# A change to a kernel

A Trainium2 kernel in Tile. Each change is traced through the code before it is run; then its result is given, and at the end why.

## The reference

~~~python
import numpy as np
import jax
import jax.numpy as jnp
def _softmax(x, axis=-1):
    return jax.nn.softmax(x, axis=axis)
def _gelu(x):
    return jax.nn.gelu(x, approximate=True)
def _silu(x):
    return jax.nn.silu(x)
def _sigmoid(x):
    return jax.nn.sigmoid(x)
def _layernorm(x, axis=-1, eps=1e-5):
    m = jnp.mean(x, axis=axis, keepdims=True)
    v = jnp.var(x, axis=axis, keepdims=True)
    return (x - m) / jnp.sqrt(v + eps)
def _scatter_add(tgt, idx, src, axis=0):
    return tgt.at[idx].add(src)
def _segment_sum(src, seg, n):
    return jax.ops.segment_sum(src, seg, n)
kernel_name = 'mk_rec_standalone_d1_rec_c7bc2d'
def setup_inputs(seed: int = 0):
    np.random.seed(seed)
    _w = jnp.asarray
    def _rec_inputs():
        import jax
        import jax.numpy as jnp
        _rk = jax.random.key(seed)
        r_xi = -0.00246261 + 1.0015 * jax.random.normal(jax.random.fold_in(_rk, 1), (1024, 39, 16), jnp.float32)
        r_xj = -0.00224831 + 0.998178 * jax.random.normal(jax.random.fold_in(_rk, 2), (1024, 39, 16), jnp.float32)
        return r_xi, r_xj
    r_xi, r_xj = _rec_inputs()
    def _L0_rec_setup():
        import jax, jax.numpy as jnp
        import numpy as np
        B, F0, F1, E, C = (256, 39, 39, 16, 1)
        _ROWS, _COLS = np.tril_indices(F1, k=-1)
        I = _ROWS.shape[0]
        BN_EPS = 1e-05
        key = jax.random.key(seed)
        k1, k2, k3 = jax.random.split(key, 3)
        xi = jax.random.normal(k1, (B, F0, E), dtype=jnp.float32)
        xj = jax.random.normal(k2, (B, F1, E), dtype=jnp.float32)
        bound = float(np.sqrt(6.0 / (E + E)))
        W = jax.random.uniform(k3, (C, E, E), dtype=jnp.float32, minval=-bound, maxval=bound)
        gamma = jnp.ones((I,), dtype=jnp.float32)
        beta = jnp.zeros((I,), dtype=jnp.float32)
        return {'xi': xi, 'xj': xj, 'W': W, 'gamma': gamma, 'beta': beta}
    _L0_rec_all = _L0_rec_setup()
    _L0_rec_in = {k: v for k, v in _L0_rec_all.items() if k in ('W', 'gamma', 'beta', )}
    del _L0_rec_all
    return {
        "r_xi": r_xi,
        "r_xj": r_xj,
        "L0_rec_W": _L0_rec_in["W"],
        "L0_rec_gamma": _L0_rec_in["gamma"],
        "L0_rec_beta": _L0_rec_in["beta"],
    }
def reference(r_xi, r_xj, L0_rec_W, L0_rec_gamma, L0_rec_beta):
    import jax
    import jax.numpy as jnp
    def _L0_rec_ref(xi, xj, W, gamma, beta):
        import jax, jax.numpy as jnp
        import numpy as np
        B, F0, F1, E, C = (256, 39, 39, 16, 1)
        _ROWS, _COLS = np.tril_indices(F1, k=-1)
        I = _ROWS.shape[0]
        BN_EPS = 1e-05
        rows = jnp.asarray(_ROWS)
        cols = jnp.asarray(_COLS)
        cross = xj[:, rows, :, None] * xi[:, cols, None, :]
        mean = jnp.mean(cross, axis=(0, 2, 3), keepdims=True)
        var = jnp.mean(jnp.square(cross - mean), axis=(0, 2, 3), keepdims=True)
        normed = (cross - mean) * jax.lax.rsqrt(var + BN_EPS)
        normed = normed * gamma[None, :, None, None] + beta[None, :, None, None]
        out = normed[:, :, None, :, :] * W[None, None, :, :, :]
        return jnp.transpose(out, (0, 2, 1, 3, 4))
    y = _L0_rec_ref(r_xi, r_xj, L0_rec_W, L0_rec_gamma, L0_rec_beta)
    return y
~~~

## The kernel

This version passes the check below.

~~~python
from contextlib import ExitStack
import concourse.bass as bass
import concourse.tile as tile
from concourse import mybir
from concourse._compat import with_exitstack
F32 = mybir.dt.float32
AF = mybir.ActivationFunctionType
ALU = mybir.AluOpType
AX = mybir.AxisListType
BN_EPS = 1e-5
T = 2
ONE, LONG, WHOLE = 30, 33, 36
FIRST_PIECES = (
    (0, 1, 3, 6, 10, 14, 19), (0, 4, 9, 14, 19), (0, 4, 11, 19), (0, 9, 19), (0, 10, 20), (0, 9, 18), (0, 10, 20), (0, 9, 18)
)
POOL_I, POOL_I_LONG, POOL_I_FIRST = 4, 5, (6, 6, 5)
POOL_SHARE, POOL_PAIRS_LONG, POOL_PAIRS_FIRST = 0.13, 8, 3
LOADS = (1, 2, 3, 4, 6, 8)
SHORT, OWN = 4, 2
OUTER, POOL_I_BESIDE = 7, 3
ROW_GROUPS = (
    (19, 20, 0, None), (20, 21, 1, None), (18, 19, 1, 2), (38, 39, 1, 8), (34, 38, 1, 9), (1, 5, 1, 10), (29, 34, 2, 36),
    (5, 10, 2, 37), (25, 29, 3, 76), (10, 14, 3, 77), (21, 25, 4, 108), (14, 18, 4, 109),
)
SHORT_GROUP = 5
@with_exitstack
def tile_pair_outer_batchnorm(
    ctx: ExitStack,
    tc: tile.TileContext,
    xi: bass.AP,
    xj: bass.AP,
    w: bass.AP,
    gamma: bass.AP,
    beta: bass.AP,
    out: bass.AP,
):
    nc = tc.nc
    P = nc.NUM_PARTITIONS
    NB, F, E = xi.shape
    NT = NB // P
    EE = E * E
    NP = F * (F - 1) // 2
    first = [r * (r - 1) // 2 for r in range(F)]
    half = T * (F - 1)
    mid = (F - 1) // 2
    tiles = [(mid, t0, t0 // T * half // 2) for t0 in range(0, NT, T)]
    slot = 0
    for r in (mid + 1, *range(F - 1, mid + 1, -1)):
        for t0 in range(0, NT, T):
            tiles.append((r, t0, slot * half))
            if r < F - 1:
                tiles.append((F - 1 - r, t0, slot * half + T * r))
            slot ^= 1
    RAW = 1
    cpool = ctx.enter_context(tc.tile_pool(name="cpool", bufs=1))
    scaled_short = ctx.enter_context(tc.tile_pool(name="scaled_short", bufs=1))
    scaled = ctx.enter_context(tc.tile_pool(name="scaled", bufs=2))
    psp = ctx.enter_context(tc.tile_pool(name="ps", bufs=1, space=bass.MemoryType.PSUM))
    xi_sb = cpool.tile([P, NT, F, E], F32, name="xi_sb")
    xj_sb = cpool.tile([P, NT, F, E], F32, name="xj_sb")
    w_sb = cpool.tile([P, 1, EE], F32, name="w_sb")
    st_sb = cpool.tile([P, 2, NP], F32, name="st_sb")
    s_sb = st_sb[:, 0:1].unsqueeze(3)
    t_sb = st_sb[:, 1]
    y_sb = cpool.tile([P, 2 * half, EE], F32, name="y_sb")
    w_dve = psp.tile([P, 1, EE], F32, name="w_dve")
    xi_v = xi.rearrange("(p t) f e -> p t f e", t=NT)
    xj_v = xj.rearrange("(p t) f e -> p t f e", t=NT)
    out_v = out.rearrange("(p t) o n i j -> p t (o n i j)", t=NT)
    flat = y_sb.rearrange("p n e -> p (n e)")
    place = {"dev": half * EE, "rest": (half + half // 2) * EE}
    stop = {"dev": (half + half // 2) * EE, "rest": 2 * half * EE}
    def scratch(part, parts, *shape):
        size = 1
        for n in shape:
            size *= n
        at = place[part]
        place[part] = at + size
        assert place[part] <= stop[part]
        ap = flat[0:parts, at : at + size]
        if len(shape) == 2:
            ap = ap.rearrange("p (a b) -> p a b", b=shape[1])
        elif len(shape) == 3:
            ap = ap.rearrange("p (a b c) -> p a b c", b=shape[1], c=shape[2])
        return ap
    G = F - 1
    devs = [scratch("dev", P, T, G, E) for _ in range(7)]
    ones = scratch("rest", P, P)
    pick = scratch("rest", G, G, P)
    total = scratch("rest", P, NT, 2 * G)
    fa = scratch("rest", P, NT, 2 * G)
    fb = scratch("rest", P, NT, 2 * G + 1)
    shift = scratch("rest", P, 2, G)
    shift_r = scratch("rest", G, 1)
    g1 = scratch("rest", G, 2 * G + 1)
    u_u, u_2 = (scratch("rest", G, 1) for _ in range(2))
    k, q1, q2, q3, uv, uv_2, v_half, mixed, low, mean, rstd, inv = (scratch("rest", G, G) for _ in range(12))
    stq = scratch("rest", G, 2, G)
    banks = [psp.tile([P, 512], F32, name=f"ps{n}") for n in range(7)]
    ps_s, ps_c, ps_g = banks[0], banks[1], banks[2:5]
    xj_short = ps_c.rearrange("p (t r i) -> p t r i", t=NT, i=E)
    ps_st = banks[5:7] + ps_g
    stt = nc.vector.scalar_tensor_tensor
    def view(n):
        r, _, u = tiles[n]
        return y_sb[:, u : u + T * r, :].rearrange("p (t n) e -> p t n e", t=T)
    def product(n, engine, t, i, src):
        r, t0, _ = tiles[n]
        y = view(n).rearrange("p t n (i j) -> p t n i j", j=E)[:, t, :, i, :]
        scale = xj_sb[:, t0 + t, r, i : i + 1]
        if engine is nc.scalar:
            nc.scalar.activation(y, src, AF.Copy, scale=scale)
        else:
            engine.tensor_scalar(y, src, scale, 1.0, ALU.mult, ALU.mult)
    def raw_products(n, engine, steps):
        r, t0, _ = tiles[n]
        for step in steps:
            t, i = divmod(step, E)
            yield lambda t=t, i=i: product(n, engine, t, i, xi_sb[:, t0 + t, 0:r, :])
    def emit(work, count):
        for _, step in zip(range(count), work):
            step()
    xs_of = {}
    def scale_xi(n):
        r, t0, _ = tiles[n]
        if r <= SHORT:
            return
        n0 = first[r]
        xs = scaled.tile([P, T, r, E], F32, tag="xs", name=f"xs_{r}_{t0}")
        nc.gpsimd.tensor_tensor(
            xs,
            xi_sb[:, t0 : t0 + T, 0:r, :],
            s_sb[:, :, n0 : n0 + r, :].to_broadcast([P, T, r, E]),
            ALU.mult,
        )
        xs_of[n] = xs
    def products(n):
        r, t0, _ = tiles[n]
        if r <= SHORT:
            xs = scaled_short.tile([P, T, r, E], F32, tag="xs_short", name=f"xs_{r}_{t0}")
            nc.vector.tensor_tensor(
                xs,
                xi_sb[:, t0 : t0 + T, 0:r, :],
                s_short[:, first[r] : first[r] + r]
                .unsqueeze(1)
                .unsqueeze(3)
                .to_broadcast([P, T, r, E]),
                ALU.mult,
            )
            for t in range(T):
                nc.vector.tensor_tensor(
                    view(n)[:, t].rearrange("p n (i j) -> p n i j", j=E),
                    xs[:, t].unsqueeze(2).to_broadcast([P, r, E, E]),
                    xj_short[:, t0 + t, r - 1 : r, :].unsqueeze(3).to_broadcast([P, r, E, E]),
                    ALU.mult,
                )
            return
        xs = xs_of.pop(n)
        if r <= OUTER:
            for t in range(T):
                nc.gpsimd.tensor_tensor(
                    view(n)[:, t].rearrange("p n (i j) -> p n i j", j=E),
                    xs[:, t].unsqueeze(2).to_broadcast([P, r, E, E]),
                    xj_sb[:, t0 + t, r : r + 1, :].unsqueeze(3).to_broadcast([P, r, E, E]),
                    ALU.mult,
                )
            return
        if n < 3:
            split = E - POOL_I_FIRST[n]
        elif r > LONG:
            split = E - POOL_I_LONG
        else:
            split = E - (POOL_I_BESIDE if SHORT < F - 1 - r <= OUTER else POOL_I)
        for t in range(T):
            for i in range(E):
                product(n, nc.scalar if i < split else nc.gpsimd, t, i, xs[:, t])
    def store(n, c0, c1, t_from=0, t_to=T):
        r, t0, _ = tiles[n]
        n0 = first[r]
        whole = n >= len(FIRST_PIECES) and r <= WHOLE
        step = 1 if r > mid and (whole or c1 == r) else t_to - t_from
        for t in range(t_from, t_to, step):
            if whole and step == 1 and t == t_to - 1:
                if c1 < r:
                    continue
                c0 = 0
            nc.sync.dma_start(
                out_v[:, t0 + t : t0 + t + step, (n0 + c0) * EE : (n0 + c1) * EE],
                view(n)[:, t : t + step, c0:c1, :].rearrange("p t n e -> p t (n e)"),
            )
    def affine(n, pairs, engines=(nc.scalar, nc.gpsimd)):
        r = tiles[n][0]
        y = view(n)
        for c in pairs:
            s_c = st_sb[:, 0, first[r] + c : first[r] + c + 1]
            t_c = t_sb[:, first[r] + c : first[r] + c + 1]
            engine = engines[c % len(engines)]
            if engine is nc.scalar:
                nc.scalar.activation(y[:, :, c, :], y[:, :, c, :], AF.Identity, bias=t_c, scale=s_c)
            else:
                engine.tensor_scalar(y[:, :, c, :], y[:, :, c, :], s_c, t_c, ALU.mult, ALU.add)
    def weigh(n):
        y = view(n)
        for c0, c1 in zip(bounds(n), bounds(n)[1:]):
            affine(n, range(c0, min(c1, OWN)), (nc.vector,))
            nc.vector.tensor_tensor(
                y[:, :, c0:c1, :],
                y[:, :, c0:c1, :],
                w_dve.unsqueeze(1).to_broadcast([P, T, c1 - c0, EE]),
                ALU.mult,
            )
            store(n, c0, c1)
    def bounds(n):
        if n < len(FIRST_PIECES):
            return FIRST_PIECES[n]
        r = tiles[n][0]
        if r <= ONE:
            return 0, r
        return 0, r // 2 + max(0, (WHOLE + 1 - r) * 3 // 2), r
    def finish(n):
        r = tiles[n][0]
        n0 = first[r]
        y = view(n)
        long = r > LONG
        p1 = r // 2 if long else r
        if long:
            share = POOL_PAIRS_LONG
        elif RAW < n < 10:
            share = POOL_PAIRS_FIRST
        else:
            share = int(r * POOL_SHARE + 0.5) if r > SHORT else 0
        p0 = p1 - share
        step = POOL_PAIRS_LONG // 2 if long else r
        for c0 in range(p0, p1, step):
            c1 = min(c0 + step, p1)
            for c in range(c0, c1):
                t_c = t_sb[:, n0 + c : n0 + c + 1]
                if long:
                    nc.scalar.activation(y[:, :, c, :], y[:, :, c, :], AF.Identity, bias=t_c)
                else:
                    nc.gpsimd.tensor_scalar(
                        y[:, :, c, :], y[:, :, c, :], t_c, 1.0, ALU.add, ALU.mult
                    )
            nc.gpsimd.tensor_tensor(
                y[:, :, c0:c1, :],
                y[:, :, c0:c1, :],
                w_sb.unsqueeze(1).to_broadcast([P, T, c1 - c0, EE]),
                ALU.mult,
            )
        size = 1 if n == RAW else T
        for t in range(0, T, size):
            for c0, c1 in zip(bounds(n), bounds(n)[1:]):
                for c in [*range(c0, min(c1, p0)), *range(max(c0, p1), c1)]:
                    stt(
                        y[:, t : t + size, c, :],
                        y[:, t : t + size, c, :],
                        t_sb[:, n0 + c : n0 + c + 1],
                        w_dve.to_broadcast([P, size, EE]),
                        ALU.add,
                        ALU.mult,
                    )
                store(n, c0, c1, t, t + size)
    with tc.manual_schedule():
        nc.gpsimd.memset(ones, 1.0)
        nc.sync.dma_start(xi_sb[:, 0, 0 : F // 2], xi_v[:, 0, 0 : F // 2])
        nc.scalar.dma_start(xi_sb[:, 0, F // 2 : F], xi_v[:, 0, F // 2 : F])
        nc.sync.dma_start(xj_sb[:, 0], xj_v[:, 0])
        def load(engine, to, source, t0, t1):
            engine.dma_start(to[:, t0:t1], source[:, t0:t1])
        for t0, t1 in zip(LOADS, LOADS[1:-2]):
            load(nc.sync, xj_sb, xj_v, t0, t1)
            load(nc.scalar, xi_sb, xi_v, t0, t1)
        nc.scalar.activation(shift_r, ones[0:G, 0:1], AF.Sqrt)
        load(nc.sync, xj_sb, xj_v, *LOADS[-3:-1])
        nc.gpsimd.memset(fb[:, :, 2 * G : 2 * G + 1], 1.0 / NB)
        nc.gpsimd.affine_select(
            out=pick, in_=ones[0:G, :].unsqueeze(1).to_broadcast([G, G, P]),
            compare_op=ALU.is_equal, fill=0.0, base=0,
            pattern=[[-1, G], [0, P]], channel_multiplier=1,
        )
        k_s = 1.0 / (P * E)
        sources = (xj_sb[:, :, 1:F], xi_sb[:, :, 0:G])
        def part(x):
            return slice(x * G, (x + 1) * G)
        def sums(t0, t1, xs=(1, 0)):
            for x in xs:
                nc.vector.tensor_reduce(
                    total[:, t0:t1, part(x)], sources[x][:, t0:t1], AX.X, ALU.add
                )
        steps = ((0, 1), (0, 0), (2, 1), (4, 1), (6, 1), (2, 0), (4, 0), (6, 0))
        def deviation(n):
            t0, x = steps[n]
            nc.gpsimd.tensor_tensor(
                devs[n % 7],
                sources[x][:, t0 : t0 + T],
                shift[:, x : x + 1, :].unsqueeze(3).to_broadcast([P, T, G, E]),
                ALU.subtract,
            )
        def square(n):
            _, x = steps[n]
            scale = 0.25 / NB**0.5 if x else 0.25
            nc.scalar.activation(devs[n % 7], devs[n % 7], AF.Square, scale=scale)
        def moments(n, t0, t1):
            first_t, x = steps[n]
            to = fb if x else fa
            nc.vector.tensor_reduce(
                to[:, t0:t1, G : 2 * G], devs[n % 7][:, t0 - first_t : t1 - first_t], AX.X, ALU.add
            )
        def means(t0, t1):
            for x, to in enumerate((fa, fb)):
                stt(
                    to[:, t0:t1, 0:G],
                    total[:, t0:t1, part(x)],
                    1.0 / (E * NB) if x else 1.0 / E,
                    ps_u[:, x : x + 1, :].to_broadcast([P, t1 - t0, G]),
                    ALU.mult,
                    ALU.subtract,
                )
        def gram(n, t0, t1):
            x = steps[n][1]
            for t in range(t0, t1):
                terms = ((0, fa[:, t, 0:G]), (2, ones[:, 0:G])) if x else ((1, fa[:, t, G : 2 * G]),)
                for acc, lhs in terms:
                    nc.tensor.matmul(
                        ps_g[acc][0:G, 0 : 2 * G + 1], lhs, fb[:, t], start=t == 0, stop=t == NT - 1
                    )
        raw0 = raw_products(0, nc.scalar, range(24))
        raw0_pool = raw_products(0, nc.gpsimd, range(24, 32))
        ps_shift = (ps_g[0][:, 0:G], ps_s[:, 0:G])
        for x in (1, 0):
            sums(0, 1, (x,))
            nc.tensor.matmul(ps_shift[x], ones, total[:, 0, part(x)], start=True, stop=True)
        nc.tensor.matmul(ps_c[0:G, 0:1], total[:, 0, 0:G], ones[:, 0:1], start=True, stop=True)
        ps_u = ps_s[:, 2 * G : 4 * G].rearrange("p (x f) -> p x f", x=2)
        nc.scalar.activation(shift[:, 1], ps_shift[1], AF.Copy, scale=k_s)
        nc.scalar.activation(ps_u[:, 1], shift[:, 1], AF.Copy, scale=1.0 / NB)
        load(nc.scalar, xi_sb, xi_v, *LOADS[-3:-1])
        load(nc.sync, xj_sb, xj_v, *LOADS[-2:])
        nc.scalar.activation(shift[:, 0], ps_shift[0], AF.Copy, scale=k_s)
        nc.scalar.copy(ps_u[:, 0], shift[:, 0])
        nc.scalar.activation(shift_r, ps_c[0:G, 0:1], AF.Copy, scale=k_s)
        def cell(n):
            return ps_c[0:G, 64 + n * G : 64 + (n + 1) * G]
        p_v_2, p_y, p_var, p_a, p_b = (cell(n) for n in range(5))
        u, v = shift_r, shift[0:G, 1, :]
        nc.scalar.activation(v_half, v, AF.Copy, scale=0.5)
        nc.scalar.activation(p_v_2, v, AF.Copy, scale=2.0)
        nc.scalar.activation(u_u, u, AF.Square)
        nc.scalar.activation(u_2, u, AF.Copy, scale=2.0)
        nc.scalar.activation(uv, v, AF.Copy, scale=u)
        nc.scalar.activation(uv_2, v, AF.Copy, scale=u_2)
        load(nc.scalar, xi_sb, xi_v, *LOADS[-2:])
        sums(1, 2)
        means(0, 2)
        sums(2, 3)
        sums(3, 4)
        means(2, 4)
        for n in range(7):
            deviation(n)
        emit(raw0, 2)
        for n in range(len(steps)):
            square(n)
            if n == 3:
                nc.scalar.dma_start(st_sb[:, 0], gamma.partition_broadcast(P))
                nc.scalar.dma_start(st_sb[:, 1], beta.partition_broadcast(P))
            elif n == 4:
                nc.scalar.dma_start(
                    w_sb[:, 0, :], w.rearrange("o i j -> (o i j)").partition_broadcast(P)
                )
            elif n < len(steps) - 1:
                emit(raw0, 2)
            t0 = steps[n][0]
            ends = (t0, t0 + 1, t0 + T) if n == len(steps) - 1 else (t0, t0 + T)
            for t0, t1 in zip(ends, ends[1:]):
                moments(n, t0, t1)
                gram(n, t0, t1)
            if n == 0:
                deviation(7)
            elif n == 1:
                sums(4, 6)
            elif n == 2:
                sums(6, 8)
                means(4, 8)
        emit(raw0_pool, 4)
        e_ab, e_a = g1[:, 0:G], g1[:, 2 * G : 2 * G + 1]
        nc.scalar.copy(g1, ps_g[0][0:G, 0 : 2 * G + 1])
        nc.scalar.activation(k, ps_g[2][0:G, 0:G], AF.Copy, scale=u)
        nc.scalar.activation(q1, v, AF.Copy, scale=e_a)
        nc.scalar.activation(q2, ps_g[2][0:G, G : 2 * G], AF.Copy, scale=u_u)
        nc.scalar.activation(q3, ps_g[0][0:G, G : 2 * G], AF.Copy, scale=u_2)
        emit(raw0, 3)
        nc.scalar.copy(w_dve, w_sb)
        emit(raw0, 4)
        nc.gpsimd.tensor_tensor(k, k, q1, ALU.add)
        nc.gpsimd.tensor_tensor(k, k, e_ab, ALU.add)
        nc.gpsimd.tensor_tensor(q2, q2, q3, ALU.add)
        nc.gpsimd.tensor_tensor(q3, uv_2, e_ab, ALU.mult)
        nc.gpsimd.tensor_tensor(q2, q2, q3, ALU.add)
        nc.gpsimd.tensor_tensor(q1, k, k, ALU.mult)
        nc.gpsimd.tensor_tensor(q2, q2, q1, ALU.subtract)
        nc.gpsimd.tensor_tensor(mean, k, uv, ALU.add)
        emit(raw0_pool, 4)
        stt(mixed, v_half, ps_g[1][0:G, 2 * G : 2 * G + 1], ps_g[1][0:G, 0:G], ALU.mult, ALU.add)
        nc.vector.tensor_mul(p_y, mixed, p_v_2)
        stt(low, ps_g[1][0:G, G : 2 * G], BN_EPS, q2, ALU.add, ALU.add)
        nc.vector.tensor_add(low, p_y, low)
        nc.vector.tensor_scalar_max(p_var, low, BN_EPS)
        nc.vector.reciprocal(inv, p_var)
        nc.scalar.activation(rstd, inv, AF.Sqrt)
        emit(raw0, 32)
        nc.vector.tensor_mul(p_a, p_var, rstd)
        stt(p_b, p_a, -0.5, rstd, ALU.mult, ALU.mult)
        stt(stq[:, 0], p_b, 1.5, rstd, ALU.add, ALU.mult)
        stt(stq[:, 1], mean, -1.0, stq[:, 0], ALU.mult, ALU.mult)
        spread_of = []
        used = [0] * len(ps_st)
        def spread(group):
            r0, r1, bank, _ = ROW_GROUPS[group]
            n0, n1 = first[r0], first[r1 - 1] + r1 - 1
            at = used[bank]
            used[bank] = at + 2 * (n1 - n0)
            ps = ps_st[bank][:, at : used[bank]].rearrange("p (x n) -> p x n", x=2)
            for r in range(r0, r1):
                nc.tensor.matmul(
                    ps[:, :, first[r] - n0 : first[r] - n0 + r],
                    pick[:, r - 1, :],
                    stq[:, :, 0:r],
                    start=True,
                    stop=True,
                )
            spread_of.append((ps, n0, n1))
        def apply(group):
            ps, n0, n1 = spread_of[group]
            nc.vector.tensor_mul(ps[:, 1], ps[:, 1], st_sb[:, 0, n0:n1])
            if group == SHORT_GROUP:
                nc.vector.tensor_mul(ps[:, 0], ps[:, 0], st_sb[:, 0, n0:n1])
                nc.vector.tensor_copy(st_sb[:, 0, n0:n1], ps[:, 0])
            else:
                nc.vector.tensor_mul(st_sb[:, 0, n0:n1], ps[:, 0], st_sb[:, 0, n0:n1])
            nc.vector.tensor_add(st_sb[:, 1, n0:n1], ps[:, 1], st_sb[:, 1, n0:n1])
        spread(0)
        apply(0)
        affine(0, range(OWN, 12))
        scale_xi(1)
        affine(0, range(12, mid))
        weigh(0)
        for group in range(1, len(ROW_GROUPS)):
            spread(group)
        s_short = spread_of[SHORT_GROUP][0][:, 0]
        apply(1)
        products(1)
        scale_xi(2)
        for n in range(1, len(tiles)):
            if n + 2 < len(tiles):
                scale_xi(n + 2)
            finish(n)
            for group, (_, _, _, tile_of) in enumerate(ROW_GROUPS):
                if n == tile_of:
                    apply(group)
            if n + 1 < len(tiles):
                products(n + 1)
            if n == 12:
                nc.scalar.copy(xj_short, xj_sb[:, :, 1 : SHORT + 1, :])
_INS = ["r_xi", "r_xj", "L0_rec_W", "L0_rec_gamma", "L0_rec_beta"]
_OUTS = [((1024, 1, 741, 16, 16), "float32")]
def kernel(**inputs):
    import numpy as _np
    import concourse.bacc as _bacc
    import concourse.tile as _tile
    from concourse import mybir as _mybir
    from concourse.bass_utils import run_bass_kernel_spmd as _run
    nc = _bacc.Bacc("TRN2", target_bir_lowering=False, num_devices=1)
    arrays, args = {}, []
    for name in _INS:
        a = _np.ascontiguousarray(inputs[name])
        arrays[f"in_{name}_dram"] = a
        args.append(nc.dram_tensor(f"in_{name}_dram", a.shape, _mybir.dt.from_np(a.dtype), kind="ExternalInput").ap())
    for i, (shape, dtype) in enumerate(_OUTS):
        dt = _mybir.dt.from_np(_np.dtype(dtype))
        args.append(nc.dram_tensor(f"out_{i}_dram", shape, dt, kind="ExternalOutput").ap())
    with _tile.TileContext(nc) as tc:
        tile_pair_outer_batchnorm(tc, *args)
    r = _run(nc, [arrays], core_ids=[0])
    got = tuple(r.results[0][f"out_{i}_dram"] for i in range(len(_OUTS)))
    return got[0]
~~~

## The check

Each version is built for the chip and then run in the instruction-level simulator with its race detector on. The run must end, and the outputs must be finite and agree with the reference within bounds. A version can fail by a data race, a semaphore race, a deadlock, NaN or inf, wrong values, a read of memory that it has not written, or a refusal by the build. The simulator fills memory that was never written with NaN and refuses most reads of bytes that still belong to an earlier tile. Tile gives a tile its slot at its first write; tiles of one tag take their slots in the order in which the code first writes them, while other ready work may be reordered; a deadlock over slots is found when the kernel is built.

## Change 1, to the kernel above

~~~diff
--- before.py
+++ after.py
@@ -15,7 +15,7 @@
 )
 POOL_I, POOL_I_LONG, POOL_I_FIRST = 4, 5, (6, 6, 5)
 POOL_SHARE, POOL_PAIRS_LONG, POOL_PAIRS_FIRST = 0.13, 8, 3
-LOADS = (1, 2, 3, 4, 6, 8)
+XI_BY_SCALAR = ((1, 2), (2, 3), (3, 4))
 SHORT, OWN = 4, 2
 OUTER, POOL_I_BESIDE = 7, 3
 ROW_GROUPS = (
@@ -68,8 +68,8 @@
     xj_v = xj.rearrange("(p t) f e -> p t f e", t=NT)
     out_v = out.rearrange("(p t) o n i j -> p t (o n i j)", t=NT)
     flat = y_sb.rearrange("p n e -> p (n e)")
-    place = {"dev": half * EE, "rest": (half + half // 2) * EE}
-    stop = {"dev": (half + half // 2) * EE, "rest": 2 * half * EE}
+    place = {"mid": half // 2 * EE, "dev": half * EE, "rest": (half + half // 2) * EE}
+    stop = {"mid": half * EE, "dev": (half + half // 2) * EE, "rest": 2 * half * EE}
     def scratch(part, parts, *shape):
         size = 1
         for n in shape:
@@ -84,17 +84,19 @@
             ap = ap.rearrange("p (a b c) -> p a b c", b=shape[1], c=shape[2])
         return ap
     G = F - 1
-    devs = [scratch("dev", P, T, G, E) for _ in range(7)]
+    H = E // 2
+    pairs = NT // T
+    squares = [scratch("dev", P, T, G, E) for _ in range(2 * pairs)]
+    halves = [scratch("mid", P, T, G, H) for _ in range(4)]
     ones = scratch("rest", P, P)
     pick = scratch("rest", G, G, P)
     total = scratch("rest", P, NT, 2 * G)
     fa = scratch("rest", P, NT, 2 * G)
     fb = scratch("rest", P, NT, 2 * G + 1)
-    shift = scratch("rest", P, 2, G)
-    shift_r = scratch("rest", G, 1)
-    g1 = scratch("rest", G, 2 * G + 1)
-    u_u, u_2 = (scratch("rest", G, 1) for _ in range(2))
-    k, q1, q2, q3, uv, uv_2, v_half, mixed, low, mean, rstd, inv = (scratch("rest", G, G) for _ in range(12))
+    first_total = scratch("rest", P, 2)
+    bias_q, bias_m = scratch("rest", P, 2), scratch("rest", P, 2)
+    u, v, u_2, v_2, u_u, v_v, uv, uv_2, v_ea, vv_ea2 = (scratch("rest", G, 1) for _ in range(10))
+    e_ab, k, kk, q1, q2, q3, q4, low, mean, rstd, inv = (scratch("rest", G, G) for _ in range(11))
     stq = scratch("rest", G, 2, G)
     banks = [psp.tile([P, 512], F32, name=f"ps{n}") for n in range(7)]
     ps_s, ps_c, ps_g = banks[0], banks[1], banks[2:5]
@@ -262,150 +264,188 @@
                 store(n, c0, c1, t, t + size)
     with tc.manual_schedule():
         nc.gpsimd.memset(ones, 1.0)
+        def load(engine, to, source, t0, t1):
+            engine.dma_start(to[:, t0:t1], source[:, t0:t1])
         nc.sync.dma_start(xi_sb[:, 0, 0 : F // 2], xi_v[:, 0, 0 : F // 2])
         nc.scalar.dma_start(xi_sb[:, 0, F // 2 : F], xi_v[:, 0, F // 2 : F])
-        nc.sync.dma_start(xj_sb[:, 0], xj_v[:, 0])
-        def load(engine, to, source, t0, t1):
-            engine.dma_start(to[:, t0:t1], source[:, t0:t1])
-        for t0, t1 in zip(LOADS, LOADS[1:-2]):
-            load(nc.sync, xj_sb, xj_v, t0, t1)
+        for t0, t1 in XI_BY_SCALAR:
             load(nc.scalar, xi_sb, xi_v, t0, t1)
-        nc.scalar.activation(shift_r, ones[0:G, 0:1], AF.Sqrt)
-        load(nc.sync, xj_sb, xj_v, *LOADS[-3:-1])
+        for t in range(4):
+            load(nc.sync, xj_sb, xj_v, t, t + 1)
+        load(nc.sync, xi_sb, xi_v, 4, 6)
+        load(nc.sync, xj_sb, xj_v, 4, 6)
+        load(nc.sync, xi_sb, xi_v, 6, 8)
+        load(nc.sync, xj_sb, xj_v, 6, 7)
+        load(nc.sync, xj_sb, xj_v, 7, 8)
+        nc.sync.dma_start(st_sb[:, 0], gamma.partition_broadcast(P))
+        nc.sync.dma_start(st_sb[:, 1], beta.partition_broadcast(P))
+        nc.sync.dma_start(w_sb[:, 0, :], w.rearrange("o i j -> (o i j)").partition_broadcast(P))
+        nc.scalar.activation(u, ones[0:G, 0:1], AF.Sqrt)
         nc.gpsimd.memset(fb[:, :, 2 * G : 2 * G + 1], 1.0 / NB)
         nc.gpsimd.affine_select(
             out=pick, in_=ones[0:G, :].unsqueeze(1).to_broadcast([G, G, P]),
             compare_op=ALU.is_equal, fill=0.0, base=0,
             pattern=[[-1, G], [0, P]], channel_multiplier=1,
         )
-        k_s = 1.0 / (P * E)
+        k_s = 1.0 / (P * E * G)
         sources = (xj_sb[:, :, 1:F], xi_sb[:, :, 0:G])
+        scale_m = (1.0 / E, 1.0 / (E * NB))
+        scale_q = (0.25, 0.25 / NB**0.5)
+        weight = (1.0, 1.0 / NB)
+        moments = (fa, fb)
+        ps_shift = (ps_c[:, 0:1], ps_s[:, 0:1])
+        half_of = {}
         def part(x):
             return slice(x * G, (x + 1) * G)
-        def sums(t0, t1, xs=(1, 0)):
-            for x in xs:
-                nc.vector.tensor_reduce(
-                    total[:, t0:t1, part(x)], sources[x][:, t0:t1], AX.X, ALU.add
+        def pair(n):
+            return slice(T * n, T * n + T)
+        def fold(to, of):
+            nc.gpsimd.tensor_tensor(to, of[..., 0:H], of[..., H:E], ALU.add)
+        def fold_sums(n, x):
+            half_of[n, x] = halves.pop()
+            fold(half_of[n, x], sources[x][:, pair(n)])
+        def sums(ts, x, of=None):
+            of = sources[x][:, ts] if of is None else of
+            nc.vector.tensor_reduce(total[:, ts, part(x)], of, AX.X, ALU.add)
+        def folded_sums(n, x):
+            sums(pair(n), x, half_of[n, x])
+        def means(n, x):
+            nc.scalar.activation(
+                moments[x][:, pair(n), 0:G],
+                total[:, pair(n), part(x)],
+                AF.Identity,
+                bias=bias_m[:, x : x + 1],
+                scale=scale_m[x],
+            )
+        def square(n, x, t=slice(0, T)):
+            nc.scalar.activation(
+                squares[2 * n + x][:, t],
+                sources[x][:, pair(n)][:, t],
+                AF.Square,
+                bias=bias_q[:, x : x + 1],
+                scale=scale_q[x],
+            )
+        def fold_squares(n, x):
+            sq = squares[2 * n + x]
+            fold(sq[..., 0:H], sq)
+        def seconds(n, x, t=slice(0, T), to=E):
+            nc.vector.tensor_reduce(
+                moments[x][:, pair(n), G : 2 * G][:, t],
+                squares[2 * n + x][:, t, :, 0:to],
+                AX.X,
+                ALU.add,
+            )
+        def gram(acc, ts):
+            for t in ts:
+                lhs = (fa[:, t, 0:G], fa[:, t, G : 2 * G], ones[:, 0:G])[acc]
+                nc.tensor.matmul(
+                    ps_g[acc][0:G, 0 : 2 * G + 1], lhs, fb[:, t], start=t == 0, stop=t == NT - 1
                 )
-        steps = ((0, 1), (0, 0), (2, 1), (4, 1), (6, 1), (2, 0), (4, 0), (6, 0))
-        def deviation(n):
-            t0, x = steps[n]
-            nc.gpsimd.tensor_tensor(
-                devs[n % 7],
-                sources[x][:, t0 : t0 + T],
-                shift[:, x : x + 1, :].unsqueeze(3).to_broadcast([P, T, G, E]),
-                ALU.subtract,
-            )
-        def square(n):
-            _, x = steps[n]
-            scale = 0.25 / NB**0.5 if x else 0.25
-            nc.scalar.activation(devs[n % 7], devs[n % 7], AF.Square, scale=scale)
-        def moments(n, t0, t1):
-            first_t, x = steps[n]
-            to = fb if x else fa
-            nc.vector.tensor_reduce(
-                to[:, t0:t1, G : 2 * G], devs[n % 7][:, t0 - first_t : t1 - first_t], AX.X, ALU.add
-            )
-        def means(t0, t1):
-            for x, to in enumerate((fa, fb)):
-                stt(
-                    to[:, t0:t1, 0:G],
-                    total[:, t0:t1, part(x)],
-                    1.0 / (E * NB) if x else 1.0 / E,
-                    ps_u[:, x : x + 1, :].to_broadcast([P, t1 - t0, G]),
-                    ALU.mult,
-                    ALU.subtract,
-                )
-        def gram(n, t0, t1):
-            x = steps[n][1]
-            for t in range(t0, t1):
-                terms = ((0, fa[:, t, 0:G]), (2, ones[:, 0:G])) if x else ((1, fa[:, t, G : 2 * G]),)
-                for acc, lhs in terms:
-                    nc.tensor.matmul(
-                        ps_g[acc][0:G, 0 : 2 * G + 1], lhs, fb[:, t], start=t == 0, stop=t == NT - 1
-                    )
-        raw0 = raw_products(0, nc.scalar, range(24))
-        raw0_pool = raw_products(0, nc.gpsimd, range(24, 32))
-        ps_shift = (ps_g[0][:, 0:G], ps_s[:, 0:G])
+        def offset(x):
+            nc.scalar.activation(
+                bias_q[:, x : x + 1], ps_shift[x], AF.Copy, scale=-k_s * scale_q[x]
+            )
+        raw0 = raw_products(0, nc.scalar, range(17))
+        raw0_pool = raw_products(0, nc.gpsimd, range(17, 32))
         for x in (1, 0):
-            sums(0, 1, (x,))
-            nc.tensor.matmul(ps_shift[x], ones, total[:, 0, part(x)], start=True, stop=True)
-        nc.tensor.matmul(ps_c[0:G, 0:1], total[:, 0, 0:G], ones[:, 0:1], start=True, stop=True)
-        ps_u = ps_s[:, 2 * G : 4 * G].rearrange("p (x f) -> p x f", x=2)
-        nc.scalar.activation(shift[:, 1], ps_shift[1], AF.Copy, scale=k_s)
-        nc.scalar.activation(ps_u[:, 1], shift[:, 1], AF.Copy, scale=1.0 / NB)
-        load(nc.scalar, xi_sb, xi_v, *LOADS[-3:-1])
-        load(nc.sync, xj_sb, xj_v, *LOADS[-2:])
-        nc.scalar.activation(shift[:, 0], ps_shift[0], AF.Copy, scale=k_s)
-        nc.scalar.copy(ps_u[:, 0], shift[:, 0])
-        nc.scalar.activation(shift_r, ps_c[0:G, 0:1], AF.Copy, scale=k_s)
+            sums(slice(0, 1), x)
+            nc.vector.tensor_reduce(first_total[:, x : x + 1], total[:, 0, part(x)], AX.X, ALU.add)
+            nc.tensor.matmul(
+                ps_shift[x], ones, first_total[:, x : x + 1], start=True, stop=True
+            )
+        sums(slice(1, 2), 1)
+        sums(slice(1, 2), 0)
+        fold_sums(1, 1)
+        fold_sums(1, 0)
+        offset(1)
+        square(0, 1)
+        offset(0)
+        square(0, 0)
+        for x in (1, 0):
+            nc.scalar.activation(
+                bias_m[:, x : x + 1], ps_shift[x], AF.Copy, scale=-k_s * weight[x]
+            )
+        means(0, 1)
+        means(0, 0)
+        square(1, 1)
+        seconds(0, 1)
+        gram(0, (0, 1))
+        gram(2, (0, 1))
+        folded_sums(1, 1)
+        folded_sums(1, 0)
+        nc.scalar.activation(u, ps_shift[0][0:G], AF.Copy, scale=k_s)
+        nc.scalar.activation(v, ps_shift[1][0:G], AF.Copy, scale=k_s)
+        square(1, 0)
+        means(1, 1)
+        means(1, 0)
+        nc.scalar.activation(u_2, u, AF.Copy, scale=2.0)
+        nc.scalar.activation(v_2, v, AF.Copy, scale=2.0)
+        nc.scalar.activation(u_u, u, AF.Square)
+        nc.scalar.activation(v_v, v, AF.Square)
+        fold_squares(0, 0)
+        seconds(0, 0, to=H)
+        gram(1, (0, 1))
+        square(2, 1)
+        fold_squares(1, 1)
+        seconds(1, 1, to=H)
+        gram(0, (2, 3))
+        gram(2, (2, 3))
+        fold_sums(2, 1)
+        fold_squares(1, 0)
+        folded_sums(2, 1)
+        fold_sums(2, 0)
+        seconds(1, 0, to=H)
+        gram(1, (2, 3))
+        nc.scalar.activation(uv, u, AF.Copy, scale=v)
+        nc.scalar.activation(uv_2, u_2, AF.Copy, scale=v)
+        square(2, 0)
+        folded_sums(2, 0)
+        fold_squares(2, 1)
+        means(2, 1)
+        means(2, 0)
+        square(3, 1)
+        sums(pair(3), 1)
+        seconds(2, 1, to=H)
+        gram(0, (4, 5))
+        gram(2, (4, 5))
+        square(3, 0, slice(0, 1))
+        square(3, 0, slice(1, 2))
+        seconds(3, 1)
+        sums(pair(3), 0)
+        means(3, 1)
+        means(3, 0)
+        gram(2, (6, 7))
+        gram(0, (6, 7))
+        seconds(2, 0)
+        gram(1, (4, 5))
+        for t in range(T):
+            seconds(3, 0, slice(t, t + 1))
+            gram(1, (6 + t,))
+        emit(raw0_pool, 4)
+        nc.scalar.copy(w_dve, w_sb)
+        nc.scalar.activation(v_ea, ps_g[0][0:G, 2 * G : 2 * G + 1], AF.Copy, scale=v)
+        nc.scalar.copy(e_ab, ps_g[0][0:G, 0:G])
+        nc.scalar.activation(k, ps_g[2][0:G, 0:G], AF.Identity, bias=v_ea, scale=u)
+        nc.scalar.activation(q2, ps_g[2][0:G, G : 2 * G], AF.Copy, scale=u_u)
+        nc.scalar.activation(q3, ps_g[0][0:G, G : 2 * G], AF.Copy, scale=u_2)
+        nc.scalar.activation(q4, ps_g[0][0:G, 0:G], AF.Copy, scale=uv_2)
+        nc.gpsimd.tensor_tensor(k, k, e_ab, ALU.add)
+        nc.gpsimd.tensor_tensor(q1, q2, q3, ALU.add)
+        nc.gpsimd.tensor_tensor(kk, k, k, ALU.mult)
+        nc.gpsimd.tensor_tensor(q1, q1, q4, ALU.add)
+        nc.gpsimd.tensor_tensor(q1, q1, kk, ALU.subtract)
+        nc.gpsimd.tensor_scalar(mean, k, uv, 1.0, ALU.add, ALU.mult)
+        emit(raw0_pool, 32)
+        emit(raw0, 2)
         def cell(n):
             return ps_c[0:G, 64 + n * G : 64 + (n + 1) * G]
-        p_v_2, p_y, p_var, p_a, p_b = (cell(n) for n in range(5))
-        u, v = shift_r, shift[0:G, 1, :]
-        nc.scalar.activation(v_half, v, AF.Copy, scale=0.5)
-        nc.scalar.activation(p_v_2, v, AF.Copy, scale=2.0)
-        nc.scalar.activation(u_u, u, AF.Square)
-        nc.scalar.activation(u_2, u, AF.Copy, scale=2.0)
-        nc.scalar.activation(uv, v, AF.Copy, scale=u)
-        nc.scalar.activation(uv_2, v, AF.Copy, scale=u_2)
-        load(nc.scalar, xi_sb, xi_v, *LOADS[-2:])
-        sums(1, 2)
-        means(0, 2)
-        sums(2, 3)
-        sums(3, 4)
-        means(2, 4)
-        for n in range(7):
-            deviation(n)
-        emit(raw0, 2)
-        for n in range(len(steps)):
-            square(n)
-            if n == 3:
-                nc.scalar.dma_start(st_sb[:, 0], gamma.partition_broadcast(P))
-                nc.scalar.dma_start(st_sb[:, 1], beta.partition_broadcast(P))
-            elif n == 4:
-                nc.scalar.dma_start(
-                    w_sb[:, 0, :], w.rearrange("o i j -> (o i j)").partition_broadcast(P)
-                )
-            elif n < len(steps) - 1:
-                emit(raw0, 2)
-            t0 = steps[n][0]
-            ends = (t0, t0 + 1, t0 + T) if n == len(steps) - 1 else (t0, t0 + T)
-            for t0, t1 in zip(ends, ends[1:]):
-                moments(n, t0, t1)
-                gram(n, t0, t1)
-            if n == 0:
-                deviation(7)
-            elif n == 1:
-                sums(4, 6)
-            elif n == 2:
-                sums(6, 8)
-                means(4, 8)
-        emit(raw0_pool, 4)
-        e_ab, e_a = g1[:, 0:G], g1[:, 2 * G : 2 * G + 1]
-        nc.scalar.copy(g1, ps_g[0][0:G, 0 : 2 * G + 1])
-        nc.scalar.activation(k, ps_g[2][0:G, 0:G], AF.Copy, scale=u)
-        nc.scalar.activation(q1, v, AF.Copy, scale=e_a)
-        nc.scalar.activation(q2, ps_g[2][0:G, G : 2 * G], AF.Copy, scale=u_u)
-        nc.scalar.activation(q3, ps_g[0][0:G, G : 2 * G], AF.Copy, scale=u_2)
-        emit(raw0, 3)
-        nc.scalar.copy(w_dve, w_sb)
-        emit(raw0, 4)
-        nc.gpsimd.tensor_tensor(k, k, q1, ALU.add)
-        nc.gpsimd.tensor_tensor(k, k, e_ab, ALU.add)
-        nc.gpsimd.tensor_tensor(q2, q2, q3, ALU.add)
-        nc.gpsimd.tensor_tensor(q3, uv_2, e_ab, ALU.mult)
-        nc.gpsimd.tensor_tensor(q2, q2, q3, ALU.add)
-        nc.gpsimd.tensor_tensor(q1, k, k, ALU.mult)
-        nc.gpsimd.tensor_tensor(q2, q2, q1, ALU.subtract)
-        nc.gpsimd.tensor_tensor(mean, k, uv, ALU.add)
-        emit(raw0_pool, 4)
-        stt(mixed, v_half, ps_g[1][0:G, 2 * G : 2 * G + 1], ps_g[1][0:G, 0:G], ALU.mult, ALU.add)
-        nc.vector.tensor_mul(p_y, mixed, p_v_2)
-        stt(low, ps_g[1][0:G, G : 2 * G], BN_EPS, q2, ALU.add, ALU.add)
-        nc.vector.tensor_add(low, p_y, low)
-        nc.vector.tensor_scalar_max(p_var, low, BN_EPS)
+        p_var, p_a, p_b = (cell(n) for n in range(3))
+        nc.scalar.activation(vv_ea2, ps_g[1][0:G, 2 * G : 2 * G + 1], AF.Copy, scale=v_v)
+        stt(low, ps_g[1][0:G, G : 2 * G], BN_EPS, q1, ALU.add, ALU.add)
+        stt(low, ps_g[1][0:G, 0:G], v_2, low, ALU.mult, ALU.add)
+        nc.vector.tensor_scalar(p_var, low, vv_ea2, BN_EPS, ALU.add, ALU.max)
         nc.vector.reciprocal(inv, p_var)
+        emit(raw0, 1)
         nc.scalar.activation(rstd, inv, AF.Sqrt)
         emit(raw0, 32)
         nc.vector.tensor_mul(p_a, p_var, rstd)
~~~

### Trace

1. The diff, in order.
 - Constants: `LOADS` goes, `XI_BY_SCALAR` comes.
 - `place`/`stop`: gain a `"mid"` part of `y_sb`.
 - Scratch: `squares` (8) replaces `devs`, `halves` (4) sits in `mid`, and the small buffers in `rest` change.
 - Loads: xi/xj, gamma, beta and w are redistributed over the sync and scalar queues.
 - Statistics: one scalar shift per input (`ps_c`, `ps_s` column 0). Squares are made by ScalarE with a bias, folds are done on GpSimd, and `gram` is split by accumulator over banks 2 to 4.
 - Raw products: split 17/15 rather than 24/8.
 - Algebra: k, q1..q4, `low` and `p_var` are rewritten. Pool tags are unchanged.

2. Scratch space. With half = 76 and EE = 256, `mid` spans elements 9728 to 19456, `dev` 19456 to 29184, and `rest` 29184 to 38912, so each holds 9728.
 - `squares`: 8 x 2x38x16 = 8 x 1216 = 9728, an exact fit; the assert uses `<=`.
 - `halves`: 4 x 608 = 2432.
 - `rest`: 128 + 4864 + 608 + 608 + 616 + 6 + 10 + 11x38 (418) + 76 = 7334.
 
 The tuple unpackings have 10 and 11 names, as their ranges do. All three parts fit.

3. Does `mid` collide with the raw products of tile 0? `tiles` puts n = 0 at row 0 with T*r = 38 rows, which is elements 0 to 9727. `mid` begins at 9728. Tile 1 starts at row 38 and does overlap it, but `products(1)` comes after the final `spread` calls, long after the last `folded_sums(2, 0)`. Tile orders that overwrite through the access history of `y_sb`. Tile 2 covers `squares` and tile 3 covers `rest`, including `pick` and `stq`; both are written later still, after every `spread`. No overlap in time is left.

4. Are all input bytes loaded? xi: t = 0 in two halves, 1, 2 and 3 from scalar, `4, 6` and `6, 8` from sync. xj: `range(4)`, then 4:6, 6:7, 7:8. gamma and beta go to `st_sb[:, 0]` and `[:, 1]`, and w to `w_sb`, all before `nc.scalar.copy(w_dve, w_sb)`. Every t from 0 to 7 is covered for both inputs.

5. Stale names. The kept tail reads `p_a`, `p_b`, `p_var`, `rstd`, `inv`, `mean`, `stq`, `pick` and `stt`, and all are still defined. `shift`, `ps_u`, `g1`, `mixed` and `devs` have no reader left. `affine` has its own parameter `pairs`, so the new outer `pairs` does not reach it. `moments` is now a tuple and is only indexed.

6. Shift, first trip. `sums(slice(0, 1), 1)` writes `total[:, 0:1, 38:76]`. The next reduce takes [128,38] to `first_total[:, 1:2]`. The matmul with `ones` gives the same sum on all 128 partitions in `ps_s[:, 0:1]`. x = 0 goes to `ps_c[:, 0:1]`. `k_s` = 1/(128·16·38) is the count summed. `offset` makes bias_q = -shift·scale_q, so `square` gives scale_q²(x - shift)², that is 1/16 and 1/(16·NB). bias_m = -shift·weight, and `means` gives mean - u and (mean - v)/NB. Both biases precede their first reader on ScalarE in code order, and Tile supplies the waits; values and order agree.

7. Is every moment written before a `gram` reads it?
 - Totals: pair 0 by two direct sums per x, pairs 1 and 2 through four `halves.pop()`, pair 3 direct. Four pops from four buffers.
 - Squares: all eight are produced, (3,0) in two t slices.
 - `fold_squares` runs for (0,0), (1,1), (1,0), (2,1), and exactly these use `to=H`. (0,1), (2,0), (3,1), (3,0) reduce all 16 elements.
 - gram(0) and gram(2) for t = 0,1 follow means(0,·) and seconds(0,1). For 2,3 they follow means(1,·) and seconds(1,1); for 4,5, seconds(2,1); for 6,7, seconds(3,1) and means(3,·).
 - gram(1) for 0,1 follows seconds(0,0); for 2,3 seconds(1,0); for 4,5 seconds(2,0); then t = 6 and 7 each follow their own slice.
 
 Column 2G of `fb` comes from the early memset. The set is complete.

8. Accumulation flags. Each accumulator visits t = 0..7 in ascending order, `start=t == 0`. Could interleaved groups clear each other? The Trainium skill's page on PSUM says a first matmul clears the written-bits of its whole bank; the accumulators lie in separate banks (`banks[2:5]`), and the shift matmuls are in banks 0 and 1. So no group touches another's bits.

9. In-place fold: `fold(sq[..., 0:H], sq)` reads halves 0:8 and 8:16 and writes 0:8 at the same positions, so no element is read after another's write. The result stays on the same partitions. Whether the AP takes an ellipsis is not printed; no printed line refuses it.

10. Algebra. Let A, B be shifted means and A2, B2 shifted mean squares. k = u·E[B] + v·E[A] + E[AB] through `bias=v_ea, scale=u` and the add of `e_ab`; mean = k + uv. The second moment minus mean² expands to E[A2B2] + 2vE[A2B] + v²E[A2] + 2uE[AB2] + u²E[B2] + (4uv - 2uv)E[AB] - k². In code: q2 = u²E[B2], q3 = 2uE[AB2], q4 = 2uvE[AB], minus kk, then `low` adds E[A2B2] + eps and 2vE[A2B], and `vv_ea2` adds v²E[A2]. Every term matches, with the same floor at BN_EPS. Inputs are near zero mean, so a shift shared by all fields costs little precision.

11. Operands. The GpSimd instructions (`k`, `q1`, `kk`, `mean`, folds) use SBUF scratch only. Both `stt` calls read one PSUM tensor, the other input being SBUF `q1` or `low`, which obeys the PSUM page's limit of one PSUM tensor input per VectorE instruction. `tensor_scalar(p_var, low, vv_ea2, BN_EPS, ...)` has a pointer in SBUF, an immediate, and a 4-byte PSUM output. Copy is given only `scale`, while Identity and Square carry [P,1] biases. All start at partition 0. Legal as printed.

12. Cells and leftovers. `cell(0..2)` are columns 64 to 177 of `ps_c`, clear of column 0. `u` gets a dummy Sqrt, then its real value before `u_2`. `emit` zips `range` first, so no step is lost: pool 4 then the remaining 11; scalar 2, 1, then 14. All 32 exist before `affine(0, ...)`.

13. Cycles. With a manual schedule each queue follows code order, and every reader stands after its writer in the code, so no wait points forward. The `scaled` tags are untouched.

14. Weighing. No fault was found. The riskiest new access is `halves` and `squares` within `y_sb`; the row starts 0, 38, 76, 114 in `tiles` and the order of `products` close it. What remains is builder behaviour on indexing. The forecast is that the version would pass.

Verdict before the run: it passes the check (chance of passing: 90 in 100).

### Result

The version passed the check. It also gave the right result on a Trainium2 chip.

## Why change 1 passed

A near version read memory that it had not written, or went out of bounds:

~~~text
RuntimeError: Attempt to read data for sbuf tensor y_sb_71 (id: 10) accessed memory that's uninitialized
~~~

From that version to this one:

~~~diff
--- before.py
+++ after.py
@@ -294,5 +294,5 @@
         weight = (1.0, 1.0 / NB)
         moments = (fa, fb)
-        ps_shift = (ps_g[0][:, 0:1], ps_s[:, 0:1])
+        ps_shift = (ps_c[:, 0:1], ps_s[:, 0:1])
         half_of = {}
         def part(x):
@@ -369,4 +369,9 @@
         means(0, 0)
         square(1, 1)
+        seconds(0, 1)
+        gram(0, (0, 1))
+        gram(2, (0, 1))
+        folded_sums(1, 1)
+        folded_sums(1, 0)
         nc.scalar.activation(u, ps_shift[0][0:G], AF.Copy, scale=k_s)
         nc.scalar.activation(v, ps_shift[1][0:G], AF.Copy, scale=k_s)
@@ -378,37 +383,32 @@
         nc.scalar.activation(u_u, u, AF.Square)
         nc.scalar.activation(v_v, v, AF.Square)
+        fold_squares(0, 0)
+        seconds(0, 0, to=H)
+        gram(1, (0, 1))
         square(2, 1)
+        fold_squares(1, 1)
+        seconds(1, 1, to=H)
+        gram(0, (2, 3))
+        gram(2, (2, 3))
+        fold_sums(2, 1)
+        fold_squares(1, 0)
+        folded_sums(2, 1)
+        fold_sums(2, 0)
+        seconds(1, 0, to=H)
+        gram(1, (2, 3))
         nc.scalar.activation(uv, u, AF.Copy, scale=v)
         nc.scalar.activation(uv_2, u_2, AF.Copy, scale=v)
         square(2, 0)
+        folded_sums(2, 0)
+        fold_squares(2, 1)
         means(2, 1)
         means(2, 0)
         square(3, 1)
-        square(3, 0, slice(0, 1))
-        square(3, 0, slice(1, 2))
-        seconds(0, 1)
-        folded_sums(1, 1)
-        folded_sums(1, 0)
-        fold_squares(0, 0)
-        gram(0, (0, 1))
-        gram(2, (0, 1))
-        seconds(0, 0, to=H)
-        gram(1, (0, 1))
-        fold_squares(1, 1)
-        fold_sums(2, 1)
-        seconds(1, 1, to=H)
-        fold_squares(1, 0)
-        folded_sums(2, 1)
-        gram(0, (2, 3))
-        gram(2, (2, 3))
-        fold_sums(2, 0)
-        seconds(1, 0, to=H)
-        gram(1, (2, 3))
-        fold_squares(2, 1)
-        folded_sums(2, 0)
         sums(pair(3), 1)
         seconds(2, 1, to=H)
         gram(0, (4, 5))
         gram(2, (4, 5))
+        square(3, 0, slice(0, 1))
+        square(3, 0, slice(1, 2))
         seconds(3, 1)
         sums(pair(3), 0)
~~~

It holds because each `means(n, x)` stands after the instruction that fills its slice of `total`. The easiest place to break this was pair 1: `means(1, 1)` reads `total[:, 2:4, 38:76]`, written only by `folded_sums(1, 1)`. Here `folded_sums(1, 1)` and `folded_sums(1, 0)` come before `square(1, 0)` and the two `means(1, ·)`; `folded_sums(2, ·)` likewise precede `means(2, ·)`.

The near version had both `folded_sums(1, ·)` after `square(3, 0, slice(1, 2))`, while `means(1, 1)` stayed earlier. A read written ahead of its only writer has nothing to wait for. `total` is scratch inside `y_sb`, and the message names `y_sb_71`; the first failing read is likely `means(1, 1)`. `means(2, 1)` had the same fault.

The deciding rule is from the code and the message: for most reads, as for `means` on `total` here, bytes must be written by an earlier instruction than their first reader.

The `ps_shift` edit is a companion. With `gram(0, (0, 1))` now ahead of the read for `u`, `ps_g[0][:, 0:1]` would have been overwritten by the `start=t == 0` matmul; `ps_c` avoids that. No run of that mix is shown.

The trace in hindsight. No step that bears on the result is false. Two details of step 11 are: `fold_sums` reads `xi_sb` and `xj_sb`, which are SBUF tiles but not scratch, and the Square calls for `u_u` and `v_v` carry no bias. Step 13 decided it, with "every reader stands after its writer in the code", which is true but stated without tracing. Step 7 listed the sums, the folds and the `gram` order, yet never set `folded_sums(1, ·)` against `means(1, ·)` or `folded_sums(2, ·)` against `means(2, ·)`, the pairs the near version broke. Step 14 named the overlap in `y_sb` as the riskiest access instead. Step 9 left the ellipsis index open, resting on unprinted builder code; the passing build settles it. The simulator run and the chip run both agree with the reference, which also supports step 10's algebra.

To carry over. When a change reorders staged reductions that share scratch, pair each reader of an intermediate slice, such as `means` on `total`, with the exact call that writes that slice, and check that the writer comes first in the code.
